# A change to a kernel

A Trainium2 kernel in raw Bass. Each change is traced through the code before it is run; then its result is given, and at the end why.

## The inputs

From the reference program:

~~~python
kernel_name = 'mk_xattn_ffn_d4_seqx_r8_e30cd0'
~~~

The reference program's inputs, by name, type and shape:

~~~text
x: float32 [4, 256, 128]
ctx_1024: float32 [4, 1601, 128]
mask_SxS2_fk1: float32 [256, 1601]
mask_1x1xSxS2_ik0: int32 [1, 1, 256, 1601]
L0_xattn_Wq: float32 [128, 128]
L0_xattn_bq: float32 [128]
L0_xattn_Wk: float32 [128, 128]
L0_xattn_bk: float32 [128]
L0_xattn_Wv: float32 [128, 128]
L0_xattn_bv: float32 [128]
L0_xattn_Wo: float32 [128, 128]
L0_xattn_bo: float32 [128]
L0_ffn_w_gate: float32 [512, 128]
L0_ffn_w_up: float32 [512, 128]
L0_ffn_w_down: float32 [128, 512]
L1_xattn_Wk: float32 [128, 128]
L1_xattn_Wv: float32 [128, 128]
L1_xattn_bv: float32 [128]
L1_xattn_Wq: float32 [128, 128]
L1_xattn_bq: float32 [128]
L1_xattn_Wo: float32 [128, 128]
L1_xattn_bo: float32 [128]
L1_ffn_ln1_w: float32 [128]
L1_ffn_ln1_b: float32 [128]
L1_ffn_w_qkv: float32 [128, 384]
L1_ffn_w_proj: float32 [128, 128]
L1_ffn_ln2_w: float32 [128]
L1_ffn_ln2_b: float32 [128]
L1_ffn_gate_w: float32 [128, 8]
L1_ffn_gate_b: float32 [8]
L1_ffn_w1: float32 [8, 128, 512]
L1_ffn_w2: float32 [8, 512, 128]
L2_xattn_w_q: float32 [128, 1024]
L2_xattn_w_k: float32 [128, 1024]
L2_xattn_w_v: float32 [128, 1024]
L2_xattn_w_o: float32 [1024, 128]
L2_ffn_clip_x: float32 [1]
L2_ffn_clip_down: float32 [1]
L2_ffn_w_gate: float32 [352, 128]
L2_ffn_w_up: float32 [352, 128]
L2_ffn_w_down: float32 [128, 352]
L3_xattn_Wq: float32 [128, 128]
L3_xattn_bq: float32 [128]
L3_xattn_Wk: float32 [128, 128]
L3_xattn_bk: float32 [128]
L3_xattn_Wv: float32 [128, 128]
L3_xattn_bv: float32 [128]
L3_xattn_Wo: float32 [128, 128]
L3_xattn_bo: float32 [128]
L3_ffn_U1: float32 [128, 32]
L3_ffn_V1: float32 [32, 512]
L3_ffn_b1: float32 [512]
L3_ffn_U2: float32 [512, 32]
L3_ffn_V2: float32 [32, 128]
L3_ffn_b2: float32 [128]
~~~

## The kernel

This version passes the check below. Parts that the changes do not touch are left out, as marked.

~~~python
from contextlib import ExitStack
import numpy as np
import concourse.bass as bass
from concourse import mybir
F32 = mybir.dt.float32
BF16 = mybir.dt.bfloat16
I32 = mybir.dt.int32
ALU = mybir.AluOpType
ACT = mybir.ActivationFunctionType
X = mybir.AxisListType.X
P = 128
D = 128
B, S, SC = 4, 256, 1601
TT = B * S // P
KT = (SC + P - 1) // P
SCP = KT * P
HEADS = 16
ROUND = 12582912.0
# ... lines 19 to 22 left out
FF2 = 352
FF2_CHUNKS = [(0, 128), (128, 128), (256, 96)]
EXPERTS, HID = 8, 512
# ... lines 26 to 40 left out
class Link:
    def __init__(self, eng, sem, per_step=0):
        self.eng, self.sem, self.per_step = eng, sem, per_step
        self.base, self.n = 0, 0
    def at(self, t):
        self.base, self.n = t * self.per_step, 0
    def __call__(self, ins):
        self.n += 1
        ins.then_inc(self.sem, 1)
        self.eng.wait_ge(self.sem, self.base + self.n)
class Core:
    def __init__(self, nc, ctx, inp):
        self.nc, self.ctx, self.inp = nc, ctx, inp
        self.sems = []
        self.x = self.sb(ctx, "x", [P, TT, D], F32)
        self.xn = self.sb(ctx, "xn", [P, TT, D], F32)
        self.xnT = self.sb(ctx, "xnT", [P, B * S], F32)
        self.ctxT = self.sb(ctx, "ctxT", [P, B, SCP], F32)
        self.ident = self.sb(ctx, "ident", [P, P], F32)
        self.identb = self.sb(ctx, "identb", [P, P], BF16)
        self.ones = self.sb(ctx, "ones", [P, P], F32)
        self.eps = self.sb(ctx, "eps", [P, 1], F32)
        self.bank = [ctx.enter_context(nc.psum_tensor(f"bank{i}", [P, 512], F32)) for i in range(4)]
        self.wide = [ctx.enter_context(nc.psum_tensor(f"wide{i}", [P, 1024], F32)) for i in range(2)]
        self.bank += [w[:, 512 * i:512 * (i + 1)] for w in self.wide for i in range(2)]
    def sb(self, ctx, name, shape, dt):
        return ctx.enter_context(self.nc.sbuf_tensor(name, shape, dt))
    def sem(self, name):
        self.sems.append(self.nc.alloc_semaphore(name=name))
        return self.sems[-1]
    def end_layer(self):
        self.nc.clear_and_free_semaphores(self.sems)
        self.nc.all_engine_barrier()
        self.sems = []
# ... lines 75 to 90 left out
def layernorm_stage(core, name, src, dst, dstT=None, affine=None, loads=(), ahead=()):
    nc = core.nc
    loaded, affine_in = core.sem(name + "_loaded"), core.sem(name + "_affine_in")
    chain, dev_ready, dev_done = core.sem(name + "_chain"), core.sem(name + "_var"), core.sem(name + "_std")
# ... lines 95 to 177 left out
def self_project_stage(core, name, w, scale, k_parts, q_stack, vs, pads, load_first):
# ... lines 179 to 185 left out
    with ExitStack() as ctx:
# ... lines 187 to 191 left out
        def part(n, j):
# ... lines 193 to 257 left out
def ffn0_stage(core, wq, mean):
# ... lines 259 to 262 left out
     h_quantized, h_turned, h_ready, down_ready, added) = (core.sem("ffn0_" + s) for s in names)
    TURN, DOWN = 2, 3
    with ExitStack() as ctx:
        sb = lambda n, shape, dt=F32: core.sb(ctx, "ffn0_" + n, shape, dt)
        back = sb("back", [P, 1])
        am, sx = sb("am", [P, TT]), sb("sx", [P, TT])
        fgu, f_down = sb("fgu", [P, 2, TT]), sb("f_down", [P, 1])
        xr, xq, xqT = sb("xr", [P, TT, D]), sb("xq", [P, TT, D], BF16), sb("xqT", [P, B * S], BF16)
        gs, hs = sb("gs", [P, 2, FF0]), sb("hs", [P, 2, FF0])
        ham, hsc, hf = sb("ham", [P, TT]), sb("hsc", [P, TT]), sb("hf", [P, TT])
        hq, hT = sb("hq", [P, 2, FF0], BF16), sb("hT", [P, 2, FF0], BF16)
        block = ctx.enter_context(nc.Block())
        g_bank, u_bank, t_bank, d_bank = core.bank[0:2], core.bank[2:4], core.bank[4:6], core.bank[6:8]
        tb = [t_bank[i][:, :].bitcast(BF16) for i in range(2)]
# ... lines 277 to 310 left out
        def _(act):
            for half in range(2):
                act.wait_ge(rounded, half + 1)
                act.activation(xq[:, 4 * half:4 * half + 4, :], xr[:, 4 * half:4 * half + 4, :], ACT.Identity,
                               bias=back[:, :]).then_inc(x_quantized, 1)
# ... lines 316 to 337 left out
        def _(dve):
# ... lines 339 to 355 left out
            chain = Link(dve, h_chain)
# ... lines 357 to 377 left out
def routed_moe_stage(core, y, z, w1, w2s, w_in, gw, gb, rank, upper, steps):
    nc = core.nc
    SLOTS, RING = TT + EXPERTS - 1, 4
# ... lines 381 to 387 left out
     gelu_done, down_ready, drained, stored, summed, blank, filled) = (core.sem("moe_" + s) for s in names)
# ... lines 389 to 392 left out
    with ExitStack() as ctx:
        sb = lambda n, shape, dt=F32: core.sb(ctx, "moe_" + n, shape, dt)
        lg, pick, best = sb("lg", [P, TT, EXPERTS]), sb("pick", [P, TT, EXPERTS]), sb("best", [P, TT])
        local = sb("local", [P, EXPERTS])
        over, tiles = sb("over", [P, EXPERTS, EXPERTS]), sb("tiles", [P, EXPERTS])
        before, base, after = sb("before", [P, EXPERTS, EXPERTS]), sb("base", [P, EXPERTS]), sb("after", [P, EXPERTS])
        at, row, row_i = sb("at", [P, TT, EXPERTS]), sb("row", [P, TT]), sb("row_i", [P, TT], mybir.dt.uint32)
# ... lines 400 to 406 left out
        g_bank, up_bank, t_bank, d_bank = core.bank[0], core.bank[1:3], core.bank[3:5], core.bank[5:7]
        n_bank = core.bank[7]
        @block.sync
        def _(sp):
# ... lines 411 to 414 left out
            sp.dma_start(sorted_in.rearrange("(s p) d -> p s d", p=P),
                         zeros[:, :].unsqueeze(1).broadcast_to([P, SLOTS, D])).then_inc(filled, 16)
# ... lines 417 to 441 left out
        def _(pe):
# ... lines 443 to 454 left out
            pe.matmul(n_bank[:, 0:EXPERTS], core.ones[:, :], local[:, :], start=True, stop=True).then_inc(count_ready, 1)
            pe.wait_ge(slots_ready, 1)
            pe.wait_ge(w_in, 16)
            def turn(s):
# ... lines 459 to 461 left out
                pe.transpose(t_bank[s % 2][:, 0:P], slots_in[:, s, :], core.ident[:, :]).then_inc(turned, 1)
# ... lines 463 to 471 left out
            def down(s, e):
# ... lines 473 to 478 left out
                ins.then_inc(down_ready, 1)
# ... lines 480 to 489 left out
        def _(act):
            for s in range(SLOTS):
                act.wait_ge(up_ready, s + 1)
                if s >= 2:
                    act.wait_ge(down_ready, s - 1)
# ... lines 495 to 497 left out
        def _(dve):
# ... lines 499 to 511 left out
            dve.tensor_reduce(local[:, :], lg[:, :, :].rearrange("p t e -> p e t"), X, ALU.add).then_inc(counted, 1)
# ... lines 513 to 538 left out
            for s in range(SLOTS + 2):
                if s < SLOTS:
                    take_turned(s)
                if s >= 2:
                    dve.wait_ge(down_ready, s - 1)
                    dve.tensor_copy(out[:, s - 2, :], d_bank[s % 2][:, 0:D]).then_inc(drained, 1)
            dve.wait_ge(summed, 1)
            for i in range(2):
                tiles_i = core.x[:, 4 * i:4 * i + 4, :]
# ... lines 548 to 694 stand in the diff
    p_ready, p_out, h_ready, gelu_done, q_ready, q_out, o_ready, biased, added, stored = (core.sem("ffn3_" + s) for s in names)
    NC = FF3 // P
    with ExitStack() as ctx:
        pT = core.sb(ctx, "ffn3_pT", [P, B * S], F32)
        hT = core.sb(ctx, "ffn3_hT", [P, 2, NC, 512], F32)
        qT = core.sb(ctx, "ffn3_qT", [P, B * S], F32)
        block = ctx.enter_context(nc.Block())
        bank = core.bank
        p_bank, h_bank = bank[0:2], (bank[2:6], bank[6:8] + bank[0:2])
        q_bank, o_bank = bank[2:4], bank[4:6]
        half = lambda c: slice(c * 512, (c + 1) * 512)
        rows = lambda i: slice(i * RANK, (i + 1) * RANK)
        @block.tensor
        def _(pe):
            for c in range(2):
                pe.matmul(p_bank[c][:, :], u1, core.xnT[:, half(c)], start=True, stop=True).then_inc(p_ready, 1)
# ... lines 711 to 715 left out
            for c in range(2):
                pe.wait_ge(gelu_done, NC * (c + 1))
# ... lines 718 to 726 left out
        def _(act):
            for c in range(2):
                act.wait_ge(h_ready, c + 1)
                for i in range(NC):
                    act.activation(hT[:, c, i, :], h_bank[c][i][:, :], ACT.Gelu_apprx_tanh, bias=b1[:, i:i + 1]).then_inc(gelu_done, 1)
        @block.vector
        def _(dve):
# ... lines 734 to 736 left out
            dve.tensor_tensor(core.x[:, :, :], core.x[:, :, :], b2.unsqueeze(1).broadcast_to([P, TT, D]), ALU.add).then_inc(biased, 1)
            dve.wait_ge(biased, 1)
            for c in range(2):
# ... lines 740 to 742 left out
                dve.tensor_tensor(core.x[:, 4 * c:4 * c + 4, :], core.x[:, 4 * c:4 * c + 4, :],
                                  o_bank[c][:, :].rearrange("p (t d) -> p t d", d=D), ALU.add).then_inc(added, 1)
        @block.sync
        def _(sp):
            out = core.inp["out"].rearrange("(t p) d -> p t d", p=P)
            for c in range(2):
                sp.wait_ge(added, c + 1)
                sp.dma_start(out[:, 4 * c:4 * c + 4, :], core.x[:, 4 * c:4 * c + 4, :]).then_inc(stored, 16)
            sp.wait_ge(stored, 32)
def quad_attention_stage(core, name, acc, wot, load_operands, loaded, ks, qx, vs, mask, maskT):
    nc = core.nc
    UNITS, QUADS = B * HEADS, B * HEADS // 4
    RING, PRT = 6, 6
    TURN = 3
    half = (SC + 1) // 2
    PIECES = [(qt, at, min(half, SC - at)) for qt in range(2) for at in (0, half)]
# ... lines 759 to 761 left out
    names = ("scored", "drained", "max_ready", "cut", "cut_done", "rows_ready", "rows_in", "turned", "exp_done", "pv_done",
             "u_out", "u_turned", "recip_done", "normed", "mixed", "mixed_out", "out_ready", "added", "setup")
    (scored, drained, max_ready, cut, cut_done, rows_ready, rows_in, turned, exp_done, pv_done, u_out, u_turned,
     recip_done, normed, mixed, mixed_out, out_ready, added, setup) = (core.sem(f"{name}_{s}") for s in names)
    S_WIDE, BANKS, U_BANK = core.wide, core.bank[0:3], core.bank[3]
    LAST = UNITS + TURN + 4
    with ExitStack() as ctx:
# ... lines 769 to 805 left out
        def _(pe):
            def bank_free(s, item):
# ... lines 808 to 814 left out
                elif before == "out":
                    pe.wait_ge(added, batch_end(t) + 1)
                else:
                    pe.wait_ge(exp_done, NG * (t - TURN) + int(before[1:]) + 1)
            def score_piece(s, n):
# ... lines 820 to 825 left out
                qt, at, w = PIECES[n]
# ... lines 827 to 831 left out
            def turned_group(s, g):
# ... lines 833 to 840 left out
                for j in range(m):
                    at, keys = (kt + j) * P, min(P, SC - (kt + j) * P)
# ... lines 843 to 918 left out
        def _(act):
# ... lines 920 to 933 left out
            for s in range(LAST):
                for g in range(NG):
# ... lines 936 to 942 left out
                    if g == 3 and pair_rows(s) is not None:
                        p = pair_rows(s)
                        at = 2 * p % RING
# ... lines 946 to 973 left out
        def _(dve):
            dve.memset(prT[:, :, KT - 1, :], 0.0).then_inc(setup, 1)
            dve.memset(U_BANK[:, 0:S], 0.0).then_inc(setup, 1)
            def maximum(s, n):
# ... lines 978 to 980 left out
                qt, at, w = PIECES[n]
# ... lines 982 to 1004 left out
            for s in range(LAST):
# ... lines 1006 to 1010 left out
                if batch_end(s) is not None:
                    b = batch_end(s)
                    tiles = acc[:, 2 * b:2 * b + 2, :]
# ... lines 1014 to 1017 left out
def row_quad_stage(core, name, acc, wot, load_operands, loaded, ks, qs, vs, mask, weights):
    nc = core.nc
    UNITS, QUADS = B * HEADS, B * HEADS // 4
    RING, PRT = 4, 6
    half = (SC + 1) // 2
    PIECES = [(qt, at, min(half, SC - at)) for qt in range(2) for at in (0, half)]
# ... lines 1024 to 1031 left out
     normed, mixed, mixed_out, out_ready, added, setup, w_in, w_chain, w_summed) = (core.sem(f"{name}_{s}") for s in names)
    raw, raw_dram, wq, mean = weights
# ... lines 1034 to 1062 left out
    with ExitStack() as ctx:
# ... lines 1064 to 1071 left out
        part = core.sb(ctx, name + "_part", [P, 3], F32)
        inv = core.sb(ctx, name + "_inv", [P, 3], F32)
# ... lines 1074 to 1084 left out
        def _(pe):
# ... lines 1086 to 1095 left out
            def score_bank(s, n, i):
                if not live(s, 0):
                    return
                qt, at, w = PIECES[n]
# ... lines 1100 to 1203 left out
        def _(act):
            copy = lambda out, src: act.activation(out, src, ACT.Copy)
            def exponent(s, qt):
# ... lines 1207 to 1209 left out
                act.activation(sc[:, s % 2, qt, 0:SC], sc[:, s % 2, qt, 0:SC], ACT.Exp, bias=nmx[:, s % 2, qt:qt + 1],
                               scale=1.0).then_inc(exp_done, 1)
# ... lines 1212 to 1294 left out
def project_stage(core, name, w, bias, scale, src, src_in, ck, k_rows, q_rows, vs, load_first, row=None, mask_work=()):
    nc = core.nc
    blocks = len(src)
    cols = src[0].shape[1]
# ... lines 1299 to 1305 left out
     ones_in, spread, blended, row_in, masked) = (core.sem(f"{name}_{s}") for s in names)
# ... lines 1307 to 1434 left out
def masked_head_layer(core, name, ln, acc, replaced, weights=None):
    nc, inp = core.nc, core.inp
    k_parts = nc.dram_tensor(name + "_k_parts", (B, HEADS, 3, 8, SCP), BF16, kind="Internal").ap()
    q_stack = nc.dram_tensor(name + "_q_stack", (HEADS, 3, 8, B * S), BF16, kind="Internal").ap()
    STACK, RING, LAST_ROW = 72, 6 if replaced else 4, MAX_ROW + 6
    half = (SC + 1) // 2
    with ExitStack() as ctx:
        sb = lambda n, shape, dt=F32: core.sb(ctx, f"{name}_{n}", shape, dt)
        wot, cols = sb("wot", [P, D]), sb("cols", [P, 3])
# ... lines 1444 to 1462 left out
        with ExitStack() as inner:
            w, bo = core.sb(inner, name + "_w", [P, 3, D], F32), core.sb(inner, name + "_bo", [P, D], F32)
            loads = [(w[:, :, :], inp[name + "_w"]), (wot[:, :], inp[name + "_wot"]), (cols[:, :], inp[name + "_cols"]),
# ... lines 1466 to 1493 left out
            for out, given in whole:
                n = out.shape[1]
                size = (n + 2) // 3
                for i in range(1, B):
                    at = (i - 1) * size
# ... lines 1499 to 1510 left out
def self_attention_layer(core, name, acc, qkv_w, wot):
# ... lines 1512 to 1520 left out
    with ExitStack() as ctx:
# ... lines 1522 to 1565 left out
        def _(pe):
            def scores(p):
# ... lines 1568 to 1572 left out
                for e in range(2):
                    for qt in range(2):
                        at = (2 * e + qt) * S
# ... lines 1576 to 1590 left out
            def turned_scores(p):
                b, h = place(p)
                pe.wait_ge(rows_in, p + 1)
                for e in range(2):
                    if p > 0:
                        pe.wait_ge(exp_done, 2 * (p - 1) + e + 1)
                    for kt in range(KTS):
                        at = b * S + kt * P
# ... lines 1599 to 1694 left out
        def _(dve):
            dve.memset(U_BANK[:, 0:S], 0.0).then_inc(setup, 1)
            for t in range(LAST):
# ... lines 1698 to 1704 left out
                if batch_at(t, 9) is not None:
                    b = batch_at(t, 9)
                    tiles = acc[:, 2 * b:2 * b + 2, :]
# ... lines 1708 to 1721 left out
def one_head_layer(core, name, acc, w, cols, bo, ctxn, ctxn_in):
# ... lines 1723 to 1727 left out
    wqt, wk, wv, wot = (w[:, i, :] for i in range(4))
# ... lines 1729 to 1732 left out
     max_ready, exp_done, turned, pv_done, u_out, wo_done, recip_done, added) = (core.sem(f"{name}_{s}") for s in names)
    turned_out = [core.sem(f"{name}_turned_out{i}") for i in range(2)]
    s_bank, t_bank, u_bank, o_bank = core.bank[0:4], core.bank[4:6], core.bank[6], core.bank[7]
    q_bank, qk_bank, wvo_bank, row_bank = core.bank[4:8], core.bank[0:4], core.bank[4], core.bank[5]
    with ExitStack() as ctx:
# ... lines 1738 to 1753 left out
        def _(pe):
# ... lines 1755 to 1761 left out
            pe.matmul(row_bank[:, 0:D], bvb[:, :], wot, start=True, stop=True).then_inc(row_made, 1)
            def score_chunk(t, c):
# ... lines 1764 to 1766 left out
                at, wide = chunks[c]
                pe.matmul(s_bank[c][:, 0:wide], qk[:, t * P:(t + 1) * P], core.ctxT[:, t // 2, at:at + wide],
                          start=True, stop=True).then_inc(scored, 1)
            def turn_group(t, g):
                kt, m = groups[g]
                if g == 0:
                    pe.wait_ge(exp_done, t + 1)
# ... lines 1774 to 1796 left out
            def output(t):
                pe.wait_ge(u_out, t + 1)
                if t > 0:
                    pe.wait_ge(added, t)
# ... lines 1801 to 1814 left out
        def _(pool):
            pool.wait_ge(row_out, 1)
            for t in range(TT):
                pool.tensor_tensor(acc[:, t, :], acc[:, t, :], row[:, :], ALU.add).then_inc(biased, 1)
# ... lines 1819 to 1827 left out
        def _(act):
# ... lines 1829 to 1834 left out
            for s in range(TILES + TURN):
                if s >= TURN:
                    copy_group(act, copy, s - TURN, 0)
                if 1 <= s <= TILES:
# ... lines 1839 to 1842 left out
                    act.activation(pr[:, t % 3, 0:SC], sc[:, t % 3, :], ACT.Exp, bias=nmx[:, t:t + 1], scale=1.0,
                                   accum_out=tot[:, t:t + 1]).then_inc(exp_done, 1)
# ... lines 1845 to 1848 left out
        def _(dve):
            dve.tensor_scalar(bvb[:, :], core.ones[:, :], cols[:, 1:2], None, ALU.mult).then_inc(bv_spread, 1)
# ... lines 1851 to 1856 left out
            dve.wait_ge(row_made, 1)
            dve.tensor_tensor(row[:, :], row_bank[:, 0:D], bo, ALU.add).then_inc(row_out, 1)
            dve.wait_ge(cleared, 1)
            def drain(t, c):
                at, wide = chunks[c]
                dve.wait_ge(scored, n * t + c + 1)
                if c == 0 and t >= 3:
                    dve.wait_ge(exp_done, t - 2)
                dve.tensor_tensor_reduce(sc[:, t % 3, at:at + wide], s_bank[c][:, 0:wide], zeros[:, 0:wide], 1.0,
                                         LOWEST, ALU.add, ALU.max, mx[:, t % 2, c:c + 1]).then_inc(drained, 1)
            for s in range(TILES + ADD):
                if s >= ADD:
# ... lines 1869 to 1873 left out
                    dve.scalar_tensor_tensor(acc[:, t, :], o_bank[:, 0:D], rtot[:, t:t + 1], acc[:, t, :], ALU.mult,
                                             ALU.add).then_inc(added, 1)
                if 0 <= s - OUT < TILES:
# ... lines 1877 to 1880 left out
                    dve.tensor_copy(u_sb[:, t % 2, :], u_bank[:, 0:P]).then_inc(u_out, 1)
# ... lines 1882 to 1885 left out
                if s < TILES:
                    for c in range(1, n):
                        drain(s, c)
                    dve.wait_ge(drained, n * (s + 1))
                    dve.tensor_reduce(nmx[:, s:s + 1], mx[:, s % 2, :], X, ALU.max, negate=True).then_inc(max_ready, 1)
                if 0 <= s - TURN < TILES:
                    t = s - TURN
# ... lines 1893 to 1899 stand in the diff
    RING = core.bank[0:3]
    U_BANK, S_WIDE = core.bank[3], core.wide
    SLOTS = ("T0", "T1", "X0", "T2", "T3", "X1", "O", "T4", "T5", "X2", "T6", "X3")
    BY_ACT = {0, 1, 2, 3, 4, 7, 8, 10}
    names = ("scored", "drained", "max_ready", "exp_done", "item_ready", "freed_by_act", "freed_by_dve", "pv_done",
             "u_out", "recip_done", "added", "cleared")
    (scored, drained, max_ready, exp_done, item_ready, freed_by_act, freed_by_dve, pv_done, u_out, recip_done, added,
     cleared) = (core.sem(f"{name}_{s}") for s in names)
    def has(s, k):
        kind = SLOTS[k][0]
        return 1 <= s <= STEPS if kind == "T" else 2 <= s <= STEPS + 1 if kind == "O" else (s + 2) // 2 < GROUPS
    made, by_act, by_dve = {}, {}, {}
    n_made = n_act = n_dve = 0
    for s in range(-2, STEPS + 2):
        for k in range(len(SLOTS)):
            if has(s, k):
                n_made += 1
                if k in BY_ACT:
                    n_act += 1
                elif SLOTS[k] != "O":
# ... lines 1920 to 1925 stand in the diff
        kT = core.sb(ctx, name + "_kT", [P, 2, SC], F32)
        vt = core.sb(ctx, name + "_vt", [P, 2, KT, P], F32)
        qT = core.sb(ctx, name + "_qT", [P, 2, S], F32)
        sc = core.sb(ctx, name + "_sc", [P, 2, 2, KT * P], F32)
        prT = core.sb(ctx, name + "_prT", [P, 2 * KT, P], F32)
        u_sb = core.sb(ctx, name + "_u", [P, 2, P], F32)
        zeros = core.sb(ctx, name + "_zeros", [P, 1024], F32)
# ... lines 1933 to 1943 left out
        def _(pe):
            def bank_free(s, k):
# ... lines 1946 to 1952 left out
                if SLOTS[j] == "O":
                    pe.wait_ge(added, 2 * (before - 2) + 2)
# ... lines 1955 to 1958 left out
            def scores(s, p):
# ... lines 1960 to 1963 left out
                at, width = PIECES[p]
# ... lines 1965 to 1974 left out
            def turn(s, k, i):
                t = s - 1
                bank_free(s, k)
                if i == 0:
                    pe.wait_ge(cleared, 1)
                    pe.wait_ge(exp_done, 2 * t + 1)
                if i == 3:
                    pe.wait_ge(exp_done, 2 * t + 2)
# ... lines 1983 to 1986 left out
            def project(s, k, i):
                b, p, _, _ = place(s + 2)
                bank = RING[k % 3]
                cols = slice(p * P, (p + 1) * P)
# ... lines 1991 to 2018 left out
            def values(s):
# ... lines 2020 to 2026 left out
                if t > 1:
                    pe.wait_ge(added, 2 * (t - 2) + 2)
                if t > 0:
                    pe.wait_ge(added, 2 * (t - 1) + 1)
# ... lines 2031 to 2046 left out
        def take(eng, copy, scaled, s, k, freed):
# ... lines 2048 to 2055 left out
            elif s % 2 == 0:
                _, _, slot, _ = place(s + 2)
                w = min(512, SC - 512 * i)
                if i == 3:
                    scaled(qT[:, slot, :], bank[:, 128:128 + S])
# ... lines 2061 to 2066 left out
        def _(act):
            copy = lambda out, src: act.activation(out, src, ACT.Copy)
            for s in range(-2, STEPS + 2):
                for k in (0, 1, 2, 3, 4, 7, 8, 10):
                    take(act, copy, None, s, k, freed_by_act)
                if 0 <= s < STEPS:
                    act.wait_ge(max_ready, s + 1)
                    for h in range(2):
                        if h == 0 and s >= 4:
# ... lines 2076 to 2084 stand in the diff
            def drain(s, p):
                at, w = PIECES[p]
                for h in range(2):
                    if p == 0 and h == 0 and s >= 2:
                        dve.wait_ge(item_ready, made[s - 1, 10])
                    dve.wait_ge(scored, score_count(s, p, h))
                    dve.tensor_tensor_reduce(sc[:, s % 2, h, at:at + w], S_WIDE[h][:, 0:w], zeros[:, 0:w], 1.0, LOWEST,
                                             ALU.add, ALU.max, mx[:, s % 2, h, p:p + 1]).then_inc(drained, 1)
            for s in range(-2, STEPS + 2):
                if 0 <= s < STEPS:
                    drain(s, 0)
                if 2 <= s <= STEPS + 1:
# ... lines 2097 to 2099 left out
                take(dve, dve.tensor_copy, scaled, s, 5, freed_by_dve)
                if 2 <= s <= STEPS + 1:
                    t = s - 2
                    b, _, _, qt = place(t)
                    tile = acc[:, 2 * b + qt, :]
                    dve.wait_ge(exp_done, 2 * t + 2)
                    dve.reciprocal(rtot[:, t % 2, :], tot[:, t % 4, :]).then_inc(recip_done, 1)
                    dve.wait_ge(recip_done, t + 1)
                    dve.wait_ge(item_ready, made[s, 6])
                    dve.scalar_tensor_tensor(tile, U_BANK[:, P:2 * P], rtot[:, t % 2, 0:1], tile, ALU.mult,
                                             ALU.add).then_inc(added, 1)
                    dve.wait_ge(added, 2 * t + 1)
                    dve.scalar_tensor_tensor(tile, RING[6 % 3][:, 0:P], rtot[:, t % 2, 1:2], tile, ALU.mult,
                                             ALU.add).then_inc(added, 1)
                if 0 <= s < STEPS:
                    drain(s, 1)
                    dve.wait_ge(drained, score_count(s, 1, 1))
# ... lines 2117 to 2122 stand in the diff
        core = Core(nc, top, inp)
        start_stage(core)
        with ExitStack() as ctx:
            wq, mean = core.sb(ctx, "f0_wq", [P, 3, FF0], BF16), core.sb(ctx, "f0_mean", [P, 3], F32)
            masked_head_layer(core, "a0", "ln0a", core.x, False, (inp["f0_w"], wq[:, :, :], mean[:, :]))
            core.end_layer()
            layernorm_stage(core, "ln0f", core.x, core.xn)
            ffn0_stage(core, wq, mean)
        core.end_layer()
        with ExitStack() as ctx:
            sb = lambda n, shape, dt=F32: core.sb(ctx, n, shape, dt)
            w, cols, bo, ctxn = sb("a1_w", [P, 4, D]), sb("a1_cols", [P, 2]), sb("a1_bo", [P, D]), sb("a1_ctxn", [P, B, KT, D])
            ctxn_in = [core.sem(f"a1_ctxn_in{b}") for b in range(B)]
            layernorm_stage(core, "ln1a", core.x, core.xn, core.xnT, loads=[
                (w[:, :, :], inp["a1_w"]), (cols[:, :], inp["a1_cols"]), (bo[:, :], inp["a1_bo"].partition_broadcast(P))],
                ahead=[(ctxn[:, b, :, :], inp["ctxn"][:, b, :, :], ctxn_in[b]) for b in range(B)])
            one_head_layer(core, "a1", core.x, w, cols[:, :], bo[:, :], ctxn, ctxn_in)
        core.end_layer()
        with ExitStack() as ctx:
            sb = lambda n, shape, dt=F32: core.sb(ctx, n, shape, dt)
            y = sb("f1_y", [P, TT, D])
            layernorm_stage(core, "ln1f", core.x, y)
            with ExitStack() as inner:
                sbi = lambda n, shape, dt=F32: core.sb(inner, n, shape, dt)
                w, wot = sbi("m1_w", [P, 3, D]), sbi("m1_wot", [P, D])
                layernorm_stage(core, "ln1s", y, core.xn, core.xnT, affine=(inp["ln1_w"], inp["ln1_b"]), loads=[
                    (w[:, :, :], inp["m1_w"]), (wot[:, :], inp["m1_wot"])])
# ... lines 2150 to 2152 left out
            w2s, w_in = sb("e1_w2", [P, EXPERTS * HID]), core.sem("e1_w_in")
            layernorm_stage(core, "ln1e", y, core.xn, core.xnT, affine=(inp["ln2_w"], inp["ln2_b"]), loads=[
                (gw[:, :], inp["e1_gw"]), (gb[:, :], inp["e1_gb"].partition_broadcast(P)),
                (rank[:, :], inp["rank"].partition_broadcast(P)), (upper[:, :], inp["upper"]),
                (steps[:, :], inp["steps"].partition_broadcast(P))], ahead=[
                (w2s[:, :].rearrange("p (e h) -> p e h", e=EXPERTS), inp["e1_w2"].rearrange("e p c d -> p e (c d)"), w_in)])
            routed_moe_stage(core, y, core.xn, inp["e1_w1"], w2s[:, :], w_in, gw[:, :], gb[:, :], rank[:, :], upper[:, :],
                             steps[:, :])
# ... lines 2161 to 2180 stand in the diff
        with ExitStack() as ctx:
            sb = lambda n, shape, dt=F32: core.sb(ctx, n, shape, dt)
            u1, v1, b1 = sb("f3_u1", [P, P]), sb("f3_v1", [P, P]), sb("f3_b1", [P, FF3 // P])
            u2, v2, b2 = sb("f3_u2", [P, FF3 // P, RANK]), sb("f3_v2", [P, D]), sb("f3_b2", [P, D])
            layernorm_stage(core, "ln3f", core.x, core.xn, core.xnT, loads=[
                (u1[:, :], inp["f3_u1"]), (v1[:, :], inp["f3_v1"]), (b1[:, :], inp["f3_b1"]),
                (u2[:, :, :], inp["f3_u2"]), (v2[:, :], inp["f3_v2"]), (b2[:, :], inp["f3_b2"].partition_broadcast(P))])
            ffn3_stage(core, u1[:, :], v1[:, :], b1, u2, v2[:, :], b2[:, :])
def lay_out(inputs):
    g = {k: np.asarray(v) for k, v in inputs.items()}
    a = {"x": g["x"].reshape(B * S, D), "ident": np.eye(P, dtype=np.float32)}
# ... lines 2192 to 2238 left out
def kernel(**inputs):
# ... lines 2240 to 2243 left out
    inp = {n: nc.dram_tensor("in_" + n, a.shape, mybir.dt.from_np(a.dtype), kind="ExternalInput").ap()
           for n, a in arrays.items()}
    inp["out"] = nc.dram_tensor("out_x", (B * S, D), F32, kind="ExternalOutput").ap()
# ... lines 2247 to 2249 left out
~~~

## The check

Each version is built for the chip and then run in the instruction-level simulator with its race detector on. The run must end, and the outputs must be finite and agree with the reference within bounds. A version can fail by a data race, a semaphore race, a deadlock, NaN or inf, wrong values, a read of memory that it has not written, or a refusal by the build. The simulator fills memory that was never written with NaN and refuses most reads of bytes that still belong to an earlier tile.

## Change 1, to the kernel above

~~~diff
--- before.py
+++ after.py
@@ -548,147 +548,144 @@
                 dve.wait_ge(gathered[i], 16 * 4)
                 dve.tensor_tensor(tiles_i, tiles_i, got[:, 4 * i:4 * i + 4, :], ALU.add).then_inc(summed, 1)
             dve.wait_ge(summed, 3)
-def ffn2_stage(core, w_gu, w_down, clips):
+def ffn2_stage(core, w, sig):
     nc = core.nc
-    names = ("chain", "w_quantized", "w_turned", "w_ready", "col_ready", "col_turned", "top_ready", "top_spread",
-             "exp_done", "gu_ready", "silu_done", "gu_read", "down_ready", "scaled", "out_turned", "w_copied", "xq_ready")
-    (chain, w_quantized, w_turned, w_ready, col_ready, col_turned, top_ready, top_spread, exp_done, gu_ready,
-     silu_done, gu_read, down_ready, scaled, out_turned, w_copied, xq_ready) = (core.sem("ffn2_" + s) for s in names)
-    top_done = core.sem("ffn2_top_done")
+    am, wqn, wdq = w
+    names = ("chain", "w_turned", "row_made", "w_copied", "row_in", "col_ready", "spread", "scales", "rounded", "xq_ready", "gu_ready",
+             "silu_done", "gu_read", "warm", "h_rounded", "hq_ready", "down_ready", "scaled", "added")
+    (chain, w_turned, row_made, w_copied, row_in, col_ready, spread, scales, rounded, xq_ready, gu_ready,
+     silu_done, gu_read, warm, h_rounded, hq_ready, down_ready, scaled, added) = (core.sem("ffn2_" + s) for s in names)
     N = B * S
     NC = len(FF2_CHUNKS)
     with ExitStack() as ctx:
         sb = lambda n, shape, dt: core.sb(ctx, "ffn2_" + n, shape, dt)
-        am = sb("am", [P, 2 * NC + 1], F32)
-        inv = sb("inv", [P, 2 * NC + 1], F32)
-        wr = sb("wr", [P, 2 * NC, D], F32)
-        wqn = sb("wqn", [P, 2 * NC, D], BF16)
-        wdn = sb("wdn", [P, NC * P], F32)
-        wdq = sb("wdq", [P, NC * P], BF16)
         wgu = sb("wgu", [P, 2 * NC, P], BF16)
         wd = sb("wd", [P, NC, P], BF16)
+        down_row = sb("down_row", [P, D], F32)
+        back = sb("back", [P, 1], F32)
         xr = sb("xr", [P, N], F32)
         xq = sb("xq", [P, N], BF16)
-        sig = sb("sig", [P, 2], F32)
-        col = sb("col", [P, 1], F32)
-        top = sb("top", [1, 1], F32)
+        col = sb("col", [P, 2], F32)
+        part = sb("part", [P, 2 * NC], F32)
+        top = sb("top", [P, 2], F32)
         sx = sb("sx", [P, 2], F32)
         rx = sb("rx", [P, 2], F32)
-        fs = sb("fs", [P, 2 * NC + 1], F32)
-        gs = sb("gs", [P, 2, 512], F32)
+        fs = sb("fs", [P, 2 * NC], F32)
+        gs = sb("gs", [P, 3, 512], F32)
         h = sb("h", [P, NC, N], F32)
         hq = sb("hq", [P, NC, N], BF16)
-        oT = sb("oT", [P, N], F32)
+        term = sb("term", [P, 4, 2, D], F32)
         block = ctx.enter_context(nc.Block())
-        bank = core.bank
-        tb = bank[0][:, :].bitcast(BF16)
-        tb2 = bank[1][:, :].bitcast(BF16)
-        work = [(c, i) for i in range(NC) for c in range(2)]
+        g_bank, u_bank, d_bank = core.bank[0:3], core.bank[3:6], core.bank[0:2]
+        tb, tb2 = core.bank[6][:, :].bitcast(BF16), core.bank[7][:, 0:256].bitcast(BF16)
+        row_bank, top_bank = core.bank[7][:, 256:384], core.bank[7][:, 384:512]
+        work = [(c, i) for c in range(2) for i in range(NC)]
         def pad(i):
             return FF2_CHUNKS[i][1]
         @block.tensor
         def _(pe):
-            pe.wait_ge(w_quantized, 2)
             for i in range(2 * NC):
                 pe.transpose(tb[:, i * P:(i + 1) * P], wqn[:, i, :], core.identb[:, :])
             for i in range(NC):
                 ins = pe.transpose(tb2[:, i * P:(i + 1) * P], wdq[:, i * P:(i + 1) * P], core.identb[:, :])
             ins.then_inc(w_turned, 1)
-            for r in range(2):
-                pe.wait_ge(col_ready, r + 1)
-                pe.transpose(bank[7][0:1, 0:P], col[:, :], core.ident[:, :]).then_inc(col_turned, 1)
-                pe.wait_ge(top_ready, r + 1)
-                pe.matmul(bank[7][:, 128:129], core.ones[0:1, :], top[:, :], start=True, stop=True).then_inc(top_spread, 1)
-                if r == 0:
-                    pe.wait_ge(xq_ready, 1)
-                    pe.wait_ge(w_ready, 1)
-                    for n, (c, i) in enumerate(work):
-                        if n >= 2:
-                            pe.wait_ge(gu_read, n - 1)
-                        rhs = xq[:, c * 512:(c + 1) * 512]
-                        pe.matmul(bank[2 + n % 2][0:pad(i), :], wgu[:, i, 0:pad(i)], rhs, start=True, stop=True)
-                        pe.matmul(bank[4 + n % 2][0:pad(i), :], wgu[:, NC + i, 0:pad(i)], rhs,
-                                  start=True, stop=True).then_inc(gu_ready, 1)
-            pe.wait_ge(xq_ready, 2)
+            pe.matmul(row_bank, am[:, 2 * NC:].broadcast_to([P, P]), core.ident[:, :], start=True, stop=True).then_inc(row_made, 1)
+            pe.wait_ge(col_ready, 1)
+            pe.matmul(top_bank, col[:, 0:1].broadcast_to([P, P]), core.ident[:, :], start=True, stop=True).then_inc(spread, 1)
+            pe.wait_ge(w_copied, 2)
+            for n, (c, i) in enumerate(work):
+                if i == 0:
+                    pe.wait_ge(xq_ready, c + 1)
+                if n >= 3:
+                    pe.wait_ge(gu_read, n - 2)
+                rhs = xq[:, c * 512:(c + 1) * 512]
+                pe.matmul(g_bank[n % 3][0:pad(i), :], wgu[:, i, 0:pad(i)], rhs, start=True, stop=True)
+                pe.matmul(u_bank[n % 3][0:pad(i), :], wgu[:, NC + i, 0:pad(i)], rhs, start=True, stop=True).then_inc(gu_ready, 1)
+            pe.wait_ge(col_ready, 2)
+            pe.matmul(top_bank, col[:, 1:2].broadcast_to([P, P]), core.ident[:, :], start=True, stop=True).then_inc(spread, 1)
             pe.wait_ge(gu_read, 2 * NC)
             for c in range(2):
-                for i in range(NC):
-                    ins = pe.matmul(bank[2 + c][:, :], wd[:, i, :], hq[:, i, c * 512:(c + 1) * 512],
-                                    start=(i == 0), stop=(i == NC - 1))
-                ins.then_inc(down_ready, 1)
-            for c in range(2):
-                pe.wait_ge(scaled, c + 1)
+                pe.wait_ge(hq_ready, NC * (c + 1))
                 for t in range(4):
-                    ins = pe.transpose(bank[4 + c][:, t * P:(t + 1) * P], oT[:, (4 * c + t) * P:(4 * c + t + 1) * P],
-                                       core.ident[:, :])
-                ins.then_inc(out_turned, 1)
+                    for i in range(NC):
+                        at = c * 512 + t * P
+                        ins = pe.matmul(d_bank[c][:, t * P:(t + 1) * P], hq[0:pad(i), i, at:at + P], wd[0:pad(i), i, :],
+                                        start=(i == 0), stop=(i == NC - 1))
+                    if t % 2 == 1:
+                        ins.then_inc(down_ready, 1)
         @block.scalar
         def _(act):
-            act.activation(sig[:, :], clips, ACT.Exp, scale=-1.0).then_inc(exp_done, 1)
+            act.activation(gs[0:1, 0, 0:1], core.ones[0:1, 0:1], ACT.Silu).then_inc(warm, 1)
             act.wait_ge(w_turned, 1)
             act.activation(wgu[:, :, :], tb[:, 0:2 * NC * P].rearrange("p (i q) -> p i q", q=P), ACT.Copy).then_inc(w_copied, 1)
             act.activation(wd[:, :, :], tb2[:, 0:NC * P].rearrange("p (i q) -> p i q", q=P), ACT.Copy).then_inc(w_copied, 1)
-            act.wait_ge(w_copied, 2)
-            act.activation(gs[0:1, 0, 0:1], core.ones[0:1, 0:1], ACT.Silu).then_inc(w_ready, 1)
-            act.wait_ge(w_ready, 1)
+            act.wait_ge(row_made, 1)
+            act.activation(down_row[:, :], row_bank, ACT.Copy).then_inc(row_in, 1)
+            act.wait_ge(warm, 1)
+            for c in range(2):
+                cols = slice(c * 512, (c + 1) * 512)
+                act.wait_ge(rounded, c + 1)
+                act.activation(xq[:, cols], xr[:, cols], ACT.Identity, bias=back[:, :]).then_inc(xq_ready, 1)
+            act.wait_ge(scales, 1)
             for n, (c, i) in enumerate(work):
                 act.wait_ge(gu_ready, n + 1)
-                if n == 0:
-                    act.wait_ge(top_done, 1)
-                if n >= 2:
-                    act.wait_ge(gu_read, n - 1)
-                act.activation(gs[0:pad(i), n % 2, :], bank[2 + n % 2][0:pad(i), :], ACT.Silu,
+                if n >= 3:
+                    act.wait_ge(gu_read, n - 2)
+                act.activation(gs[0:pad(i), n % 3, :], g_bank[n % 3][0:pad(i), :], ACT.Silu,
                                scale=fs[0:pad(i), i:i + 1]).then_inc(silu_done, 1)
+            for n, (c, i) in enumerate(work):
+                cols = slice(c * 512, (c + 1) * 512)
+                act.wait_ge(h_rounded, n + 1)
+                act.activation(hq[0:pad(i), i, cols], h[0:pad(i), i, cols], ACT.Identity,
+                               bias=back[0:pad(i), :]).then_inc(hq_ready, 1)
         @block.vector
         def _(dve):
             link = Link(dve, chain)
-            link(dve.tensor_reduce(am[:, 0:2 * NC], w_gu, X, ALU.max, apply_absolute_value=True))
-            link(dve.tensor_reduce(am[:, 2 * NC:], w_down, X, ALU.max, apply_absolute_value=True))
-            link(dve.tensor_scalar(am[:, :], am[:, :], 1.0 / 127.0, None, ALU.mult))
-            link(dve.reciprocal(inv[:, :], am[:, :]))
-            for i in range(2 * NC):
-                dve.tensor_scalar(wr[:, i, :], w_gu[:, i, :], inv[:, i:i + 1], ROUND, ALU.mult, ALU.add)
-            link(dve.tensor_scalar(wdn[:, 0:FF2], w_down, inv[:, 2 * NC:], ROUND, ALU.mult, ALU.add))
-            dve.tensor_scalar(wqn[:, :, :], wr[:, :, :], ROUND, 127.0, ALU.subtract, ALU.min).then_inc(w_quantized, 1)
-            dve.memset(wdq[:, FF2:], 0.0)
-            dve.memset(h[96:P, NC - 1, :], 0.0)
-            dve.tensor_scalar(wdq[:, 0:FF2], wdn[:, 0:FF2], ROUND, 127.0, ALU.subtract, ALU.min).then_inc(w_quantized, 1)
-            dve.wait_ge(exp_done, 1)
-            link(dve.tensor_scalar(sig[:, :], sig[:, :], 1.0, None, ALU.add))
-            link(dve.reciprocal(sig[:, :], sig[:, :]))
-            def scale_of(r, data):
-                dve.tensor_reduce(col[:, :], data, X if r == 0 else mybir.AxisListType.XY, ALU.max,
-                                  apply_absolute_value=True).then_inc(col_ready, 1)
-                dve.wait_ge(col_turned, r + 1)
-                dve.tensor_reduce(top[:, :], bank[7][0:1, 0:P], X, ALU.max).then_inc(top_ready, 1)
-                dve.wait_ge(top_spread, r + 1)
-                link(dve.tensor_scalar(sx[:, r:r + 1], bank[7][:, 128:129], sig[:, r:r + 1], 1.0 / 127.0, ALU.mult, ALU.mult))
+            dve.memset(back[:, :], -ROUND)
+            dve.memset(part[:, :], 0.0)
+            def scale_of(r):
+                dve.wait_ge(spread, r + 1)
+                link(dve.tensor_reduce(top[:, r:r + 1], top_bank, X, ALU.max))
+                link(dve.tensor_scalar(sx[:, r:r + 1], top[:, r:r + 1], sig[:, r:r + 1], 1.0 / 127.0, ALU.mult, ALU.mult))
                 link(dve.reciprocal(rx[:, r:r + 1], sx[:, r:r + 1]))
-            scale_of(0, core.xnT[:, :])
-            dve.tensor_scalar(fs[:, :], am[:, :], sx[:, 0:1], None, ALU.mult).then_inc(top_done, 1)
-            link(dve.tensor_scalar(xr[:, :], core.xnT[:, :], rx[:, 0:1], ROUND, ALU.mult, ALU.add))
-            link(dve.tensor_scalar(xr[:, :], xr[:, :], ROUND, 127.0, ALU.subtract, ALU.min))
-            dve.tensor_scalar(xq[:, :], xr[:, :], -128.0, None, ALU.max).then_inc(xq_ready, 1)
-            dve.wait_ge(top_done, 1)
+            def magnitude(n):
+                c, i = work[n]
+                dve.wait_ge(gu_read, n + 1)
+                return dve.tensor_reduce(part[0:pad(i), n:n + 1], h[0:pad(i), i, c * 512:(c + 1) * 512], X, ALU.max,
+                                         apply_absolute_value=True)
+            dve.tensor_reduce(col[:, 0:1], core.xnT[:, :], X, ALU.max, apply_absolute_value=True).then_inc(col_ready, 1)
+            scale_of(0)
+            for c in range(2):
+                cols = slice(c * 512, (c + 1) * 512)
+                link(dve.tensor_scalar(xr[:, cols], core.xnT[:, cols], rx[:, 0:1], ROUND, ALU.mult, ALU.add))
+                dve.tensor_scalar(xr[:, cols], xr[:, cols], ROUND + 127.0, ROUND - 128.0, ALU.min, ALU.max).then_inc(rounded, 1)
+                if c == 0:
+                    dve.tensor_scalar(fs[:, :], am[:, 0:2 * NC], sx[:, 0:1], None, ALU.mult).then_inc(scales, 1)
+            dve.wait_ge(scales, 1)
             for n, (c, i) in enumerate(work):
                 dve.wait_ge(silu_done, n + 1)
-                dve.scalar_tensor_tensor(h[0:pad(i), i, c * 512:(c + 1) * 512], bank[4 + n % 2][0:pad(i), :],
-                                         fs[0:pad(i), NC + i:NC + i + 1], gs[0:pad(i), n % 2, :],
+                dve.scalar_tensor_tensor(h[0:pad(i), i, c * 512:(c + 1) * 512], u_bank[n % 3][0:pad(i), :],
+                                         fs[0:pad(i), NC + i:NC + i + 1], gs[0:pad(i), n % 3, :],
                                          ALU.mult, ALU.mult).then_inc(gu_read, 1)
-            dve.wait_ge(gu_read, 2 * NC)
-            scale_of(1, h[:, :, :])
-            link(dve.tensor_scalar(h[:, :, :], h[:, :, :], rx[:, 1:2], ROUND, ALU.mult, ALU.add))
-            link(dve.tensor_scalar(h[:, :, :], h[:, :, :], ROUND, 127.0, ALU.subtract, ALU.min))
-            dve.tensor_scalar(hq[:, :, :], h[:, :, :], -128.0, None, ALU.max).then_inc(xq_ready, 1)
-            link(dve.tensor_scalar(fs[:, 2 * NC:], am[:, 2 * NC:], sx[:, 1:2], None, ALU.mult))
-            for c in range(2):
-                dve.wait_ge(down_ready, c + 1)
-                dve.tensor_scalar(oT[:, c * 512:(c + 1) * 512], bank[2 + c][:, :], fs[:, 2 * NC:], None,
-                                  ALU.mult).then_inc(scaled, 1)
-            for c in range(2):
-                dve.wait_ge(out_turned, c + 1)
-                link(dve.tensor_tensor(core.x[:, 4 * c:4 * c + 4, :], core.x[:, 4 * c:4 * c + 4, :],
-                                       bank[4 + c][:, :].rearrange("p (t d) -> p t d", d=D), ALU.add))
+                if n > 0:
+                    magnitude(n - 1)
+            link(magnitude(2 * NC - 1))
+            dve.tensor_reduce(col[:, 1:2], part[:, :], X, ALU.max).then_inc(col_ready, 1)
+            scale_of(1)
+            for n, (c, i) in enumerate(work):
+                piece = h[0:pad(i), i, c * 512:(c + 1) * 512]
+                link(dve.tensor_scalar(piece, piece, rx[0:pad(i), 1:2], ROUND, ALU.mult, ALU.add))
+                dve.tensor_scalar(piece, piece, ROUND + 127.0, ROUND - 128.0, ALU.min, ALU.max).then_inc(h_rounded, 1)
+            dve.wait_ge(row_in, 1)
+            for g in range(4):
+                tiles = core.x[:, 2 * g:2 * g + 2, :]
+                dve.wait_ge(down_ready, g + 1)
+                dve.scalar_tensor_tensor(term[:, g, :, :], d_bank[g // 2][:, g % 2 * 256:g % 2 * 256 + 256].rearrange("p (t d) -> p t d", d=D),
+                                         sx[:, 1:2], down_row[:, :].unsqueeze(1).broadcast_to([P, 2, D]), ALU.mult,
+                                         ALU.mult).then_inc(scaled, 1)
+                dve.wait_ge(scaled, g + 1)
+                dve.tensor_tensor(tiles, tiles, term[:, g, :, :], ALU.add).then_inc(added, 1)
+            dve.wait_ge(added, 4)
 def ffn3_stage(core, u1, v1, b1, u2, v2, b2):
     nc = core.nc
     names = ("p_ready", "p_out", "h_ready", "gelu_done", "q_ready", "q_out", "o_ready", "biased", "added", "stored")
@@ -1893,7 +1890,7 @@
                     dve.wait_ge(exp_done, t + 1)
                     dve.reciprocal(rtot[:, t:t + 1], tot[:, t:t + 1]).then_inc(recip_done, 1)
             dve.wait_ge(added, TILES)
-def pair_layer(core, name, acc, wq, wk, wv, wo):
+def pair_layer(core, name, acc, wq, wk, wv, wo, quantised):
     nc = core.nc
     DH, GROUPS = 64, B * HEADS // 2
     STEPS, SPARE = 2 * GROUPS, KT * P - SC
@@ -1920,6 +1917,8 @@
                     n_dve += 1
             made[s, k], by_act[s, k], by_dve[s, k] = n_made, n_act, n_dve
     PIECES = [(0, 1024), (1024, SC - 1024)]
+    QUANTISE = STEPS - 20
+    w_chain, sig_ready = core.sem(name + "_w_chain"), core.sem(name + "_sig_ready")
     def score_count(s, p, h):
         return 4 * s + 2 * p + h + 1
     with ExitStack() as ctx:
@@ -2076,9 +2075,35 @@
                             act.wait_ge(recip_done, s - 3)
                         act.activation(sc[:, s % 2, h, 0:SC], sc[:, s % 2, h, 0:SC], ACT.Exp, bias=nmx[:, s % 2, h:h + 1],
                                        scale=1.0, accum_out=tot[:, s % 4, h:h + 1]).then_inc(exp_done, 1)
+                if s == QUANTISE:
+                    act.activation(quantised[-1][:, :], quantised[2], ACT.Exp, scale=-1.0).then_inc(sig_ready, 1)
         @block.vector
         def _(dve):
             scaled = lambda out, src: dve.tensor_scalar(out, src, DH ** -0.5, None, ALU.mult)
+            link = Link(dve, w_chain)
+            w_gu, w_down, clips, am, inv, wqn, wdq, sig = quantised
+            NC = len(FF2_CHUNKS)
+            def quantise(s):
+                if s == QUANTISE:
+                    link(dve.tensor_reduce(am[:, 0:2 * NC], w_gu, X, ALU.max, apply_absolute_value=True))
+                elif s == QUANTISE + 1:
+                    link(dve.tensor_reduce(am[:, 2 * NC:], w_down, X, ALU.max, apply_absolute_value=True))
+                    link(dve.tensor_scalar(am[:, :], am[:, :], 1.0 / 127.0, None, ALU.mult))
+                    link(dve.reciprocal(inv[:, :], am[:, :]))
+                elif s == QUANTISE + 2:
+                    for i in range(2 * NC):
+                        ins = dve.tensor_scalar(w_gu[:, i, :], w_gu[:, i, :], inv[:, i:i + 1], ROUND, ALU.mult, ALU.add)
+                    link(ins)
+                elif s == QUANTISE + 3:
+                    link(dve.tensor_scalar(w_down, w_down, inv[:, 2 * NC:], ROUND, ALU.mult, ALU.add))
+                    link(dve.tensor_scalar(wqn[:, :, :], w_gu, ROUND, 127.0, ALU.subtract, ALU.min))
+                elif s == QUANTISE + 4:
+                    dve.memset(wdq[:, FF2:], 0.0)
+                    link(dve.tensor_scalar(wdq[:, 0:FF2], w_down, ROUND, 127.0, ALU.subtract, ALU.min))
+                elif s == QUANTISE + 5:
+                    dve.wait_ge(sig_ready, 1)
+                    link(dve.tensor_scalar(sig[:, :], sig[:, :], 1.0, None, ALU.add))
+                    link(dve.reciprocal(sig[:, :], sig[:, :]))
             dve.memset(zeros[:, :], 0.0)
             dve.memset(sc[:, :, :, SC:], 0.0).then_inc(cleared, 1)
             dve.wait_ge(cleared, 1)
@@ -2117,6 +2142,7 @@
                     dve.tensor_reduce(nmx[:, s % 2, :], mx[:, s % 2, :, :], X, ALU.max, negate=True).then_inc(max_ready, 1)
                 take(dve, dve.tensor_copy, scaled, s, 9, freed_by_dve)
                 take(dve, dve.tensor_copy, scaled, s, 11, freed_by_dve)
+                quantise(s)
             dve.wait_ge(added, 2 * STEPS)
 def build(nc, inp):
     with ExitStack() as top:
@@ -2161,20 +2187,23 @@
         core.end_layer()
         with ExitStack() as ctx:
             sb = lambda n, shape, dt=F32: core.sb(ctx, n, shape, dt)
-            wq, wk, wv = (sb("a2_" + n, [P, HEADS * 64]) for n in ("wq", "wk", "wv"))
-            wo = sb("a2_wo", [P, HEADS // 2, D])
-            layernorm_stage(core, "ln2a", core.x, core.xn, core.xnT, loads=[
-                (wq[:, :], inp["a2_wq"]), (wk[:, :], inp["a2_wk"]), (wv[:, :], inp["a2_wv"]), (wo[:, :, :], inp["a2_wo"])])
-            pair_layer(core, "a2", core.x, wq, wk, wv, wo)
-        core.end_layer()
-        with ExitStack() as ctx:
-            sb = lambda n, shape, dt=F32: core.sb(ctx, n, shape, dt)
-            wgu, wdn, clips = sb("f2_wgu", [P, 6, D]), sb("f2_wdn", [P, FF2]), sb("f2_clips", [P, 2])
-            layernorm_stage(core, "ln2f", core.x, core.xn, core.xnT, loads=[
-                (wgu[:, :, :], inp["f2_wgu"]), (wdn[:, :], inp["f2_wdn"]),
-                (clips[:, 0:1], inp["f2_clip_x"].partition_broadcast(P)),
-                (clips[:, 1:2], inp["f2_clip_down"].partition_broadcast(P))])
-            ffn2_stage(core, wgu[:, :, :], wdn[:, :], clips[:, :])
+            NC = len(FF2_CHUNKS)
+            am, sig, wqn, wdq = sb("f2_am", [P, 2 * NC + 1]), sb("f2_sig", [P, 2]), sb("f2_wqn", [P, 2 * NC, D], BF16), sb("f2_wdq", [P, NC * P], BF16)
+            with ExitStack() as inner:
+                sbi = lambda n, shape, dt=F32: core.sb(inner, n, shape, dt)
+                wq, wk, wv = (sbi("a2_" + n, [P, HEADS * 64]) for n in ("wq", "wk", "wv"))
+                wo = sbi("a2_wo", [P, HEADS // 2, D])
+                wgu, wdn, clips = sbi("f2_wgu", [P, 2 * NC, D]), sbi("f2_wdn", [P, FF2]), sbi("f2_clips", [P, 2])
+                inv = sbi("f2_inv", [P, 2 * NC + 1])
+                layernorm_stage(core, "ln2a", core.x, core.xn, core.xnT, loads=[
+                    (wq[:, :], inp["a2_wq"]), (wk[:, :], inp["a2_wk"]), (wv[:, :], inp["a2_wv"]), (wo[:, :, :], inp["a2_wo"]),
+                    (wgu[:, :, :], inp["f2_wgu"]), (wdn[:, :], inp["f2_wdn"]),
+                    (clips[:, 0:1], inp["f2_clip_x"].partition_broadcast(P)),
+                    (clips[:, 1:2], inp["f2_clip_down"].partition_broadcast(P))])
+                pair_layer(core, "a2", core.x, wq, wk, wv, wo, (wgu[:, :, :], wdn[:, :], clips[:, :], am, inv, wqn, wdq, sig))
+            core.end_layer()
+            layernorm_stage(core, "ln2f", core.x, core.xn, core.xnT)
+            ffn2_stage(core, (am, wqn, wdq), sig)
         core.end_layer()
         masked_head_layer(core, "a3", "ln3a", core.x, True)
         core.end_layer()
~~~

### Trace

1. Hunks in order.
 - `ffn2_stage` is rewritten. It takes `(am, wqn, wdq)` and `sig`. `tb` sits in bank 6. `tb2`, `row_bank` and `top_bank` all sit in bank 7. The gate and up banks become rings of three (banks 0-2 and 3-5), and `d_bank` is banks 0-1. Rounding is split between DVE and ACT, and the down product comes out token-major.
 - `pair_layer` gains `quantised`, `QUANTISE = STEPS - 20`, and the semaphores `w_chain` and `sig_ready`.
 - ACT gains one Exp at `s == QUANTISE`. DVE gains `quantise(s)` at the end of each step.
 - `build` puts the `f2` weights in the `a2` layer's scope and drops the loads from `ln2f`.

2. Do the quantising steps read only written bytes? STEPS = 64, so QUANTISE = 44 and the steps are s = 44 to 49, inside `range(-2, 66)`. The tuple has eight members in the unpacked order, so `quantised[-1]` is `sig` and `quantised[2]` is `clips`. `wgu`, `wdn` and `clips` are among the loads of `ln2a`; the lines of `layernorm_stage` that wait for loads are left out. At 44, `am[:, 0:6]` is written; at 45, `am[:, 6:]`, then the scaling and `inv`, each linked. At 46 six in-place writes touch separate slices, and `link(ins)` waits for the last; the Trainium skill's PSUM page calls the VectorE queue strict FIFO. At 48 `wdq[:, 352:384]` is zeroed and `wdq[:, 0:352]` filled, with a link behind both. All of `wqn`, `wdq` and `am` is written before the layer ends.

3. Can `sig_ready` block? ACT increments it at s = 44, after that step's exponents; DVE waits at s = 49. ACT at 44 needs nothing from DVE at 49, so the wait is met.

4. Lifetimes and space: `am`, `sig`, `wqn` and `wdq` belong to the outer context and survive `inner`. The pair layer grows by about 7 KiB over roughly 130 KiB, far from 208 KiB. `core.end_layer()` stands before `ln2f`, so the barrier orders the quantiser's writes before PE reads them.

5. Operands: `tb2` is `bank[7][:, 0:256].bitcast(BF16)`, 512 bf16 columns, of which 384 are used. `am[:, 6:].broadcast_to([P, P])` as stationary against `ident` gives out[m, n] = am[n], the per-output-column scale. `col` broadcast the same way puts all 128 maxima on each partition, and `tensor_reduce` takes their maximum. The `term` instruction has one PSUM tensor, one SBUF tensor and an SBUF scalar, which is legal.

6. Ring counts. For n = 0, 1, 2 PE writes g/u banks 0, 1, 2 freely. At n = 3 it waits `gu_read` 2 - 1 = 1, so DVE has finished item 0, which itself waited for `silu_done` 1. At n = 5 it waits for 3, so item 2 is done. ACT's `gs[n % 3]` uses the same counts. These close.

7. Second scale: `part` is zeroed; `magnitude(n - 1)` waits `gu_read` n, and item 5 is linked before `col[:, 1:2]` is made. Rows 96-127 of the chunk-2 columns stay 0. `top_bank` is rewritten only after `col_ready` 2, which DVE raises after its first reading of it. Closed.

8. Values: clipping at `ROUND + 127` and `ROUND - 128`, followed by ACT adding -ROUND, is exact in fp32 and gives integers that bf16 holds. Tile `t` of half `c` lands in `d_bank[c]` columns 128t; group g = 2c + t // 2 reads columns 256(g % 2) and adds to `core.x` tiles 2g and 2g + 1. Indices agree. K is cut to `pad(i)` on both operands, so the removed memset of `h[96:P]` is not missed.

9. Accumulation flags: in `d_bank[0]` the group t = 0 finishes i = 0..2 before t = 1 opens with `start`. The bits cleared belong to a finished group, so sums stay right.

10. Is `d_bank` read while PE still writes that bank? PE raises `down_ready` at `if t % 2 == 1`, so after t = 1 in bank 0. It then goes straight to t = 2 and 3, still in `d_bank[0]`, columns 256-511, with no wait. DVE for g = 0 does `dve.wait_ge(down_ready, g + 1)` = 1 and reads `d_bank[0]` columns 0-255. Six matmuls remain for PE while DVE streams 256 elements. Nothing orders them, and both use all four quadrants of bank 0. No byte is shared, but the PSUM page says a TensorE write and a VectorE read of one bank and quadrant collide even in disjoint columns. The same repeats in bank 1 for g = 2.

11. Is bank 7 ordered among its three users? After `w_turned`, PE writes `row_bank` with no wait on ACT, and `top_bank` after only `col_ready` 1. ACT meanwhile reads `tb2` after copying `tb`. No `w_copied` wait stands before `top_bank`; `pe.wait_ge(w_copied, 2)` follows it. DVE's read of `top_bank` is also unordered with ACT's reads of `tb2` and `row_bank`. DVE's 1024-element reduce and ACT's first copy take similar times, so overlap is plausible. A second place of the same kind.

12. Does anything else close these? The one neighbouring wait in PE's down loop is `hq_ready`, raised by ACT; at c = 0 it is already passed before t = 0. Nothing returns from DVE to PE between t = 1 and t = 2. The pair does not close. The printed passing code mostly gives each product its own bank, as with `n_bank`, `row_bank` and `o_bank`.

13. Remaining waits form no cycle: ACT reaches `rounded` after `row_made`, which needs only PE's first instructions; DVE needs `spread`, raised before PE waits for `w_copied`.

14. Weighing: values, counts, space and lifetimes hold. The fault is unordered access to one PSUM bank by different engines: bank 7 comes first in program order, while bank 0 in the down product overlaps on nearly any schedule. The check counts a bank conflict as a data race. The doubt is that no byte overlaps, so a detector working on bytes would let it through. The forecast is a PSUM bank conflict.

Verdict before the run: it fails with a data race (chance of passing: 42 in 100).

### Result

The version failed with a data race.

~~~text
PsumBankConflict: PSUM bank conflict (core 0): Activation READ(wide1) and the earlier PE WRITE(wide1) both use PSUM bank 7, partitions 0-31, and nothing orders them: the earlier instruction is PE instruction #8736 and engine Activation is only synchronized with PE instructions through #8735.
Prior Instruction I-21821 :  PE Matmult out=[dt.float32@wide1_set+768:[[1024, 128], [1, 128]]] in=[dt.float32@ident_set:[[128, 128], [1, 128]], dt.float32@f2_am_set+6:[[7, 128], [0, 128]]] start_tensor_calc=True stop_tensor_calc=True tile_size=(128, 128) tile_position=(0, 0)  update:S[ffn2_row_made]++1
Current Instruction I-21876 : ACT Activation out=[dt.bfloat16@ffn2_wd_set:[[384, 128], [1, 384]]] in=[dt.bfloat16@wide1_set+1024:[[2048, 128], [1, 384]], 0, 1, 0] func=ActivationFunctionType.Copy  update:S[ffn2_w_copied]++1
~~~

## Trying a fix

Step 11 found it: PE #8736 writes `row_bank` (`wide1` offset 768) while ACT's `wd` copy reads `tb2`, both bank 7, ACT synchronized only through #8735. Bank 7 needs `w_copied` and `row_in` waits; step 10's down product needs one bank per group.

~~~diff
--- before.py
+++ after.py
@@ -577,5 +577,5 @@
         term = sb("term", [P, 4, 2, D], F32)
         block = ctx.enter_context(nc.Block())
-        g_bank, u_bank, d_bank = core.bank[0:3], core.bank[3:6], core.bank[0:2]
+        g_bank, u_bank, d_bank = core.bank[0:3], core.bank[3:6], core.bank[0:4]
         tb, tb2 = core.bank[6][:, :].bitcast(BF16), core.bank[7][:, 0:256].bitcast(BF16)
         row_bank, top_bank = core.bank[7][:, 256:384], core.bank[7][:, 384:512]
@@ -590,8 +590,9 @@
                 ins = pe.transpose(tb2[:, i * P:(i + 1) * P], wdq[:, i * P:(i + 1) * P], core.identb[:, :])
             ins.then_inc(w_turned, 1)
+            pe.wait_ge(w_copied, 2)
             pe.matmul(row_bank, am[:, 2 * NC:].broadcast_to([P, P]), core.ident[:, :], start=True, stop=True).then_inc(row_made, 1)
+            pe.wait_ge(row_in, 1)
             pe.wait_ge(col_ready, 1)
             pe.matmul(top_bank, col[:, 0:1].broadcast_to([P, P]), core.ident[:, :], start=True, stop=True).then_inc(spread, 1)
-            pe.wait_ge(w_copied, 2)
             for n, (c, i) in enumerate(work):
                 if i == 0:
@@ -610,5 +611,5 @@
                     for i in range(NC):
                         at = c * 512 + t * P
-                        ins = pe.matmul(d_bank[c][:, t * P:(t + 1) * P], hq[0:pad(i), i, at:at + P], wd[0:pad(i), i, :],
+                        ins = pe.matmul(d_bank[2 * c + t // 2][:, t % 2 * P:(t % 2 + 1) * P], hq[0:pad(i), i, at:at + P], wd[0:pad(i), i, :],
                                         start=(i == 0), stop=(i == NC - 1))
                     if t % 2 == 1:
@@ -681,5 +682,5 @@
                 tiles = core.x[:, 2 * g:2 * g + 2, :]
                 dve.wait_ge(down_ready, g + 1)
-                dve.scalar_tensor_tensor(term[:, g, :, :], d_bank[g // 2][:, g % 2 * 256:g % 2 * 256 + 256].rearrange("p (t d) -> p t d", d=D),
+                dve.scalar_tensor_tensor(term[:, g, :, :], d_bank[g][:, 0:256].rearrange("p (t d) -> p t d", d=D),
                                          sx[:, 1:2], down_row[:, :].unsqueeze(1).broadcast_to([P, 2, D]), ALU.mult,
                                          ALU.mult).then_inc(scaled, 1)
~~~

Every change of engine on bank 7 now follows a completed access: ACT's copies, PE's row product, ACT's row copy, PE's maxima, DVE's reduce. ACT raises `w_copied` before it waits for `row_made`, so no cycle appears. Groups g = 0 to 3 use banks 0 to 3, all free after `gu_read` reaches 6, and each is read after its own `down_ready`. The remaining risk is a hidden fault in the rewritten rounding or in left-out lines. Chance of passing: 88 in 100.

The patched version passed the check.

The run confirms that bank 7's new order leaves no reported conflict and closes no cycle; the patched version was not run on a chip. The patch cures the fault. It gives up the overlap of PE's row product with ACT's copies and holds the first maxima behind `row_in`. "Bank 7 needs" both waits only while the results share it; separate banks would also do. Nor does the down product need "one bank per group": two banks would do if DVE waited for `down_ready` 2 before g = 0 and for 4 before g = 2, so that PE had finished the bank. The `d_bank` hunks, mending step 10's place, were not tested alone.

## Why change 1 failed

The rule that decides the case is on the Trainium skill's PSUM page, "PSUM — Partial Sum Buffer": a TensorE write and a ScalarE read conflict by bank and quadrant, whatever their columns. Before the change `tb2` had bank 1 to itself, and the scale products used bank 7 in a handshake with DVE.

A chip would be exposed too: that page measured this pairing, disjoint columns included, raising `PSUM_COLLISION` with mostly wrong data when the accesses overlap in time. This kernel on a chip: not run.

The trace in hindsight. The forecast was right, and step 11 decided it. Step 14 rightly puts bank 7 first in program order. Its claim that bank 0 "overlaps on nearly any schedule" does not follow from the code: PE may start the c = 0 products after `hq_ready` 3, while DVE must still round items 3 to 5 before it reads `d_bank[0]`, so PE may be done by then. What the code does show is that nothing orders the two. Step 14's doubt, that "a detector working on bytes would let it through", is settled: for accesses to PSUM by different engines, the detector works by bank and quadrant.

Step 7 holds for what it claims: the second write of `top_bank` comes after `w_copied` 2, `xq_ready` and `col_ready` 2, and so after the earlier reads of bank 7. It does not deal with the first writes, where the fault lies. Step 6 has a slip: at n = 3 the printed wait is `n - 2`, so the sum is 3 - 2 = 1, not "2 - 1 = 1"; the count 1 is right.

Step 10's second place, `d_bank[0]` read after t = 1 while PE writes t = 2, was not reached by the message. The patched version lacks it, since each group g has its own `d_bank[g]`, so no run shows that fault by itself. Step 2 leaned on left-out load waits, and step 4 on an estimated total.

To carry over. When a change packs several small PSUM results into one bank, list every engine that touches that bank and check that waits order any two accesses by different engines to the same quadrant of it, in both directions and reads against reads included. Disjoint columns order nothing.
